# A change to a kernel

A Trainium2 kernel in Tile. Each change is traced through the code before it is run; then its result is given, and at the end why.

## The inputs

From the reference program:

~~~python
kernel_name = 'mk_conv_preact_d2_conv_nchw48_bc757a'
def setup_inputs(seed: int = 0):
    np.random.seed(seed)
    _w = jnp.asarray
    def _rec_inputs():
        import jax
        import jax.numpy as jnp
        _gk = jax.random.key(seed)
        x = -0.0004039 + 1 * jax.random.normal(jax.random.fold_in(_gk, 1), (32, 48, 64, 128), jnp.float32)
        return x
    x = _rec_inputs()
    def _L0_conv_setup():
        import jax, jax.numpy as jnp
        import numpy as np
        B, C, H, W = (32, 48, 64, 128)
        K = 5
        def _conv1d(x, w, b):
            y = jax.lax.conv_general_dilated(x, w, window_strides=(1,), padding=[(2, 2)], dimension_numbers=('NCH', 'OIH', 'NCH'))
            return y + b[None, :, None]
        key = jax.random.key(seed)
        ks = jax.random.split(key, 7)
        s = 0.02
        return {'x': jax.random.normal(ks[0], (B, C, H, W), dtype=jnp.float32), 'down_w': jax.random.normal(ks[1], (C, C, K), dtype=jnp.float32) * s, 'down_b': jax.random.normal(ks[2], (C,), dtype=jnp.float32) * s, 'right_w': jax.random.normal(ks[3], (C, C, K), dtype=jnp.float32) * s, 'right_b': jax.random.normal(ks[4], (C,), dtype=jnp.float32) * s, 'left_w': jax.random.normal(ks[5], (C, C, K), dtype=jnp.float32) * s, 'left_b': jax.random.normal(ks[6], (C,), dtype=jnp.float32) * s}
    _L0_conv_all = _L0_conv_setup()
    _L0_conv_in = {k: v for k, v in _L0_conv_all.items() if k in ('down_w', 'down_b', 'right_w', 'right_b', 'left_w', 'left_b', )}
    del _L0_conv_all
    def _L1_conv_setup():
        import jax, jax.numpy as jnp
        import numpy as np
        B, C, H, W = (32, 48, 64, 128)
        K = 5
        def _conv1d(x, w, b):
            y = jax.lax.conv_general_dilated(x, w, window_strides=(1,), padding=[(2, 2)], dimension_numbers=('NCH', 'OIH', 'NCH'))
            return y + b[None, :, None]
        key = jax.random.key(seed)
        ks = jax.random.split(key, 7)
        s = 0.02
        return {'x': jax.random.normal(ks[0], (B, C, H, W), dtype=jnp.float32), 'down_w': jax.random.normal(ks[1], (C, C, K), dtype=jnp.float32) * s, 'down_b': jax.random.normal(ks[2], (C,), dtype=jnp.float32) * s, 'right_w': jax.random.normal(ks[3], (C, C, K), dtype=jnp.float32) * s, 'right_b': jax.random.normal(ks[4], (C,), dtype=jnp.float32) * s, 'left_w': jax.random.normal(ks[5], (C, C, K), dtype=jnp.float32) * s, 'left_b': jax.random.normal(ks[6], (C,), dtype=jnp.float32) * s}
    _L1_conv_all = _L1_conv_setup()
    _L1_conv_in = {k: v for k, v in _L1_conv_all.items() if k in ('down_w', 'down_b', 'right_w', 'right_b', 'left_w', 'left_b', )}
    del _L1_conv_all
    return {
        "x": x,
        "L0_conv_down_w": _L0_conv_in["down_w"],
        "L0_conv_down_b": _L0_conv_in["down_b"],
        "L0_conv_right_w": _L0_conv_in["right_w"],
        "L0_conv_right_b": _L0_conv_in["right_b"],
        "L0_conv_left_w": _L0_conv_in["left_w"],
        "L0_conv_left_b": _L0_conv_in["left_b"],
        "L1_conv_down_w": _L1_conv_in["down_w"],
        "L1_conv_down_b": _L1_conv_in["down_b"],
        "L1_conv_right_w": _L1_conv_in["right_w"],
        "L1_conv_right_b": _L1_conv_in["right_b"],
        "L1_conv_left_w": _L1_conv_in["left_w"],
        "L1_conv_left_b": _L1_conv_in["left_b"],
    }
~~~

## The kernel

This version passes the check below. Parts that the changes do not touch are left out, as marked.

~~~python
from contextlib import ExitStack
import concourse.bass as bass
import concourse.tile as tile
from concourse import mybir
from concourse._compat import with_exitstack
F32 = mybir.dt.float32
AF = mybir.ActivationFunctionType
ALU = mybir.AluOpType
C = 48
ODD = 64
P = ODD + C
TAPS = 5
GROUPS = 16
GN_EPS = 1e-5
SIDES = (slice(0, C), slice(ODD, ODD + C))
GB = 8
E8 = 8
FULL = 128
NG = E8 * C // FULL
NQ = 4
LOAD = 16
DOWN, RIGHT, LEFT = range(3)
PIECES = (
# ... lines 24 to 34 left out
PRODUCTS = (
# ... lines 36 to 45 left out
BORDER = 2 * C
COLUMNS = {(0, 2, 1): BORDER, (2, 0, -1): BORDER, (0, 1, 0): FULL - C // 3}
# ... lines 48 to 56 left out
        at, to, n = mine[0]
# ... lines 58 to 65 left out
WEIGHT_RUNS = weight_runs()
PHASES = (
    ("rows", 0, 0),
    ("rows", 0, 1),
    ("cols", 0, 0),
    ("rows", 0, 2),
    ("rows", 0, 3),
    ("cols", 0, 1),
    ("rows", 1, 0),
    ("rows", 1, 1),
    ("rows", 1, 2),
    ("rows", 1, 3),
    ("cols", 1, 0),
    ("cols", 1, 1),
)
JOINED = (8, 9)
# ... lines 82 to 90 left out
):
    nc = tc.nc
    B, _, H, W = x.shape
    NK = W // E8
    NH = H // E8
    KQ = NK // NQ
    WQ = W // NQ
    N = NK * GB
    RUN = KQ * GB
    LINE = E8 * RUN
    UNIT = NH * LINE
    SLOT = 2 * NG * UNIT
    HALF = H // 2
    NGRP = B // GB
    BN = 512
    CHANNEL = H * W * GB
    PAD = 1024
    WEIGHTS = NG * NG * FULL
    PR = C * H // FULL
    NBN = PR * W // BN
    assert N == FULL and SLOT == NG * HALF * N and SLOT == 6 * UNIT
    assert GB * PR * W == 2 * SLOT and PR % E8 == 0
    cpool = ctx.enter_context(tc.tile_pool(name="cpool", bufs=1))
    stat_pool = ctx.enter_context(tc.tile_pool(name="stat", bufs=1))
    dram = ctx.enter_context(tc.tile_pool(name="dram", bufs=1, space=bass.MemoryType.DRAM))
    ps_step = ctx.enter_context(
        tc.tile_pool(name="ps_step", bufs=1, space=bass.MemoryType.PSUM)
    )
    ps_rows = ctx.enter_context(
        tc.tile_pool(name="ps_rows", bufs=1, space=bass.MemoryType.PSUM)
    )
    ps_stat = ctx.enter_context(
        tc.tile_pool(name="ps_stat", bufs=1, space=bass.MemoryType.PSUM)
    )
    def const(shape, name):
        return cpool.tile(shape, F32, tag=name, name=name)
    arena = const([FULL, 3 * SLOT + 4 * UNIT], "arena")
    slot = [arena[:, i * SLOT : (i + 1) * SLOT] for i in range(3)]
# ... lines 129 to 144 left out
    def kept(name):
        return [
            dram.tile([C, CHANNEL + PAD], F32, tag=f"{name}{g}", name=f"{name}{g}")[:, 0:CHANNEL]
            for g in range(NGRP)
        ]
    source = [
        [
            dram.tile([E8 * NQ, C, UNIT], F32, tag=f"xin{g}", name=f"xin{g}")
            if g
            else dram.tile([C, H, NQ, LINE], F32, tag=f"xin{g}", name=f"xin{g}")
            for g in range(NGRP)
        ],
        [
            dram.tile([NQ, NH, E8 * C, LINE], F32, tag=f"mid{g}", name=f"mid{g}")
# ... lines 159 to 162 left out
    taps = [
        [dram.tile([C, TAPS, C], F32, tag=f"taps{i}{j}", name=f"taps{i}{j}") for j in range(3)]
        for i in range(2)
    ]
    spill = [
        dram.tile([2 * NG, FULL, UNIT], F32, tag=f"spill{i}", name=f"spill{i}")
        for i in range(4)
    ]
    HELD = (2, 1, 0)
    held = {
        (j, half): dram.tile([NG, FULL, UNIT], F32, tag=f"held{j}{half}", name=f"held{j}{half}")
# ... lines 174 to 176 left out
    def by_row(t, e, h0, h1, q):
        t = t.rearrange("c (i q a e n) -> e a c i q n", i=E8, q=NQ, a=NH, e=E8)[e, h0 // E8]
        t = t[:, h0 % E8 : h0 % E8 + h1 - h0]
        return t.rearrange("c i q n -> c (i q) n") if q is None else t[:, :, q]
    def x_by_row(t, e, h0, h1):
        t = t.rearrange("(i q) c (a e n) -> e a c i q n", i=E8, a=NH, e=E8)[e, h0 // E8]
        return t[:, h0 % E8 : h0 % E8 + h1 - h0].rearrange("c i q n -> c (i q) n")
    def x_by_col(t, e, j):
        return t[e * NQ + j]
    def natural_row(t, e, h0, h1):
        return t.rearrange("c h q (e n) -> e c (h q) n", e=E8)[e, :, h0 * NQ : h1 * NQ]
    def natural_put(t, r):
        t = t.rearrange("c (a i) q n -> i (c a) (q n)", i=E8)[r % E8]
        return t.rearrange("(p r) n -> r p n", r=PR // E8)[r // E8]
    def natural_col(t, e, j):
        return t.rearrange("c (a i) q n -> i q c a n", i=E8)[e, j]
    def by_quarter(t, e, h0, h1, q):
        t = t[q].rearrange("a (i c) (e n) -> e c (a i) n", i=E8, e=E8)
        return t[e, :, h0:h1]
    def by_unit(t, o, j):
        at = [(o * FULL, 0, FULL)]
        if o == NG - 1:
            at = [(6 * C, 0, 2 * C), (5 * C + C // 3, 2 * C, FULL)]
        t = t[j].rearrange("a m n -> m a n")
        return [(t[r : r + p1 - p0], p0, p1) for r, p0, p1 in at]
    def by_line(t):
        return t.rearrange("p (a n) -> p a n", a=NH)
    def x_put(t, r):
        t = t.rearrange("(i q) c (a n) -> i (c a) q n", i=E8, a=NH)[r % E8]
        return t.rearrange("(p r) q n -> r p q n", r=PR // E8)[r // E8]
    def by_col(t, e, j):
        return t.rearrange("c (i q n) -> i q c n", i=E8, q=NQ)[e, j]
    def dma(dst, src, queue=None):
        (queue or nc.sync).dma_start(dst, src)
# ... lines 211 to 213 left out
    def in_order(fn, *args):
        traced = nc.cur_bb.bb.instructions
        n = len(traced)
        fn(*args)
        for ins in traced[n:]:
            if ins.engine in tail:
                tc.add_manual_dep(
# ... lines 221 to 227 left out
            if ins.engine in queues and "DMA" in ins.opcode:
                if fn in together and "queue" in tail:
                    tc.add_manual_dep(
# ... lines 231 to 239 left out
    def pieces(o):
        return [(e, c0, c1, p0) for e, c0, c1, g, p0 in PIECES if g == o]
    coeffs = {}
    def slots(k):
        return (0, 1, 2) if k % 2 == 0 else (2, 1, 0)
    def load_weights(key: str, layer: int, way: int, dma=dma):
        t = taps[layer][way]
        for j in range(TAPS):
            d, si = divmod(TAPS - 1 - j, 2)
            dma(t[:, j], w[SIDES[si], layer, way, d, SIDES[0]])
        nc.gpsimd.memset(wt[key], 0.0)
        for c0, c1, i, p0, at, to, n in WEIGHT_RUNS:
            dma(
                wt[key][p0 : p0 + c1 - c0, i, to : to + n],
                t[c0:c1].rearrange("c k m -> c (k m)")[:, at : at + n],
            )
    def sided(t):
        return t.rearrange("(c s) n -> s c n", s=2)
    def blocks(t, n):
        nc.vector.memset(t, 1.0 / E8)
        for base, step in ((0, 1), (E8 - 1, -1)):
            nc.gpsimd.affine_select(
                t,
                t,
                pattern=[[-step * E8, GROUPS], [0, n]],
                compare_op=ALU.is_ge,
                fill=0.0,
                base=base,
                channel_multiplier=step,
            )
    def load_row_masks():
        for e, c0, c1, o, p0 in PIECES:
            dma(mask_in[p0 : p0 + c1 - c0, o], mask[c0:c1, SIDES[0]])
    def make_masks():
        blocks(mask_x.rearrange("p (g n) -> p g n", g=GROUPS), E8)
        each = mask_in[:, 0]
        blocks(each.rearrange("p (g n) -> p g n", g=GROUPS), C // GROUPS)
        for e, c0, c1, o, p0 in PIECES:
            nc.gpsimd.tensor_copy(maskp[:, o, p0 : p0 + c1 - c0], each[:, c0:c1])
    def spread_row_masks():
        by = C // GROUPS
        for n in range(E8):
            nc.gpsimd.tensor_scalar(
                mask_r.rearrange("p o (g n) -> p n o g", n=E8)[:, n],
                mask_in.rearrange("p o (g n) -> p n o g", n=by)[:, 0],
                2.0 / E8,
                None,
                ALU.mult,
            )
    def stat_tile(shape, name, key):
        return stat_pool.tile(shape, F32, tag=name, name=f"{name}_{key}")
    def scaling(key, layer, g, averages, masks, slack=0):
        n = len(masks)
        yield from averages(key, slack)
        mean_p, var_p = averages.result
        pool = nc.gpsimd
        def average(ps, *terms):
            for k, rhs in enumerate(terms):
                for i in range(n):
                    nc.tensor.matmul(
                        ps,
                        masks[i],
                        rhs[:, i],
                        start=k == 0 and i == 0,
                        stop=k == len(terms) - 1 and i == n - 1,
                    )
        def expand(ps, *terms):
            for o in range(NG):
                for k, rhs in enumerate(terms):
                    nc.tensor.matmul(
                        ps[:, o], maskp[:, o], rhs, start=k == 0, stop=k == len(terms) - 1
                    )
        def small(name):
            return stat_tile([FULL, NG, GB], name, key)
        ps = ps_stat.tile([FULL, 2 * NG + 2, GB], F32, tag="ps_stat", name=f"ps_{key}")
        average(ps[:, 0], mean_p)
        yield
        scale, offset = (
            stat_pool.tile(
# ... lines 319 to 325 left out
        dev = spare[:, 0:n]
        if not slack:
            far = ps[:, 1 + NG : 2 + NG]
            nc.vector.tensor_tensor(far, mean_p, ps[:, 0:1], ALU.subtract)
# ... lines 330 to 398 left out
    class InputStats:
        def __init__(self, key, nv):
            self.nv = nv
            self.mv = stat_tile([FULL, 1, GB, 2], "mv_x", key)
            if nv:
                self.st = stat_tile([FULL, nv, NBN * 6], "bn", key)
            if nv < GB:
                self.sum, self.neg, self.dev2 = (
                    stat_tile([FULL, GB, NBN], f"{n}_x", key)[:, nv:] for n in ("sum", "neg", "dev2")
                )
        def take(self, i, nat, b):
            for n in range(nat.shape[-1] // BN):
                at = slice(6 * (i + n), 6 * (i + n + 1))
                nc.vector.bn_stats(self.st[:, b, at], nat[:, b, n * BN : (n + 1) * BN])
        def aggregate(self, b):
            nc.vector.bn_aggr(self.mv[:, 0, b], self.st[:, b])
        def take_others(self, i, nat):
            k = nat.shape[-1] // BN
            for square in (False, True):
                for b in range(self.nv, GB):
                    for n in range(k):
# ... lines 420 to 429 left out
                        else:
# ... lines 431 to 435 left out
                            )
                if not square:
                    at = slice(i, i + k)
                    nc.scalar.mul(self.neg[:, :, at], self.sum[:, :, at], -1.0 / BN)
# ... lines 440 to 465 left out
    class ResultStatsV:
        def __init__(self, key):
            self.st = stat_tile([FULL, NG * GB, NQ * 6], "bn", key)
        def take(self, j, g, nat, b):
            view = nat.rearrange("p (n b) -> p b n", b=GB)
            nc.vector.bn_stats(self.st[:, g * GB + b, 6 * j : 6 * (j + 1)], view[:, b])
        def __call__(self, key, slack):
            mv = stat_tile([FULL, NG, GB, 2], "mv_r", key)
            for g in range(NG):
                for b in range(GB):
                    nc.vector.bn_aggr(mv[:, g, b], self.st[:, g * GB + b])
                yield
            self.result = mv[:, :, :, 0], mv[:, :, :, 1]
    class ResultStatsA:
        def __init__(self, key):
            self.sum, self.neg, self.dev2 = (
                stat_tile([FULL, NG * GB, NQ], n, key) for n in ("sum", "neg", "dev2")
            )
        def take(self, j, g, nat):
            n = UNIT // GB
            view = nat.rearrange("p (n b) -> p b n", b=GB)
            at = slice(g * GB, (g + 1) * GB)
            for b in range(GB):
                i = g * GB + b
                nc.scalar.activation(
                    junk[:, 0:n], view[:, b], AF.Identity, accum_out=self.sum[:, i, j : j + 1]
                )
            nc.scalar.mul(self.neg[:, at, j], self.sum[:, at, j], -1.0 / n)
            for b in range(GB):
                i = g * GB + b
                nc.scalar.activation(
                    junk[:, 0:n],
                    view[:, b],
                    AF.Square,
                    bias=self.neg[:, i, j : j + 1],
                    accum_out=self.dev2[:, i, j : j + 1],
                )
        def __call__(self, key, slack):
# ... lines 504 to 523 left out
            self.result = tuple(t.rearrange("p (g b) -> p g b", g=NG) for t in (mean, var))
    x_masks = [mask_x]
    r_masks = [mask_r[:, g] for g in range(NG)]
    def flat(b):
        return x[b].rearrange("c h w -> (c h w)").rearrange("(p m) -> p m", p=FULL)
    def take_in(g, r0, nat):
        n = nat.shape[-1] // W
        src = x[g * GB : (g + 1) * GB].rearrange("b c h w -> b (c h w)")
        src = src.rearrange("b (p m) -> p b m", p=FULL)
        dma(nat, src[:, :, r0 * W : (r0 + n) * W])
    def permute(nat, r0, perm, engines):
        rows = perm.shape[-1] // (W * GB)
        src = nat.rearrange("p b (r q k e) -> p r q e k b", q=NQ, k=KQ, e=E8)
        dst = perm.rearrange("p (r q e k b) -> p r q e k b", r=rows, q=NQ, e=E8, b=GB)
        for i in range(rows * NQ):
            r, q = divmod(i, NQ)
            eng = engines[i * len(engines) // (rows * NQ)]
            copy = eng.copy if eng is nc.scalar else eng.tensor_copy
            copy(dst[:, r, q], src[:, r0 + r, q])
    def put_out(g, r, perm):
        n = perm.shape[-1] // (W * GB)
        for i in range(n):
            one = perm[:, i * W * GB : (i + 1) * W * GB]
            if g:
                dma(x_put(source[0][g], r + i), one.rearrange("p (q n) -> p q n", q=NQ))
            else:
                dma(natural_put(source[0][g], r + i), one)
    def row_views(k):
        return [slot[i].rearrange("p (o h n) -> p o h n", o=NG, h=HALF) for i in slots(k)]
    def place(k, h):
        first = k
        while first in JOINED:
            first -= 1
        since = k - first
        turned = (since + 1) // 2 % 2 if h < HALF else since % 2
        c = h % HALF // E8
        return HALF // E8 - 1 - c if turned else c
    def rows_at(k, h0, h1):
        places = sorted(place(k, h) for h in range(h0, h1, E8))
        at = places[0] * E8 + h0 % E8
        assert h0 // HALF == (h1 - 1) // HALF and places[-1] - places[0] == len(places) - 1
        return row_views(k)[h0 // HALF][:, :, at : at + h1 - h0]
    def row(k, h):
        return rows_at(k, h, h + 1)[:, :, 0]
    def move_rows(k, h0, h1, to_dram, q=None):
        _, layer, g = PHASES[k]
        t = (ups if to_dram else source)[layer][g]
        for h in range(h0, h1, E8):
            end = min(h1, h + E8)
            view = rows_at(k, h, end)
            for o in range(NG):
                for e, c0, c1, p0 in pieces(o):
                    here = view[p0 : p0 + c1 - c0, o]
                    if to_dram:
                        there = by_row(t, e, h, end, q)[c0:c1]
                    else:
                        there = (x_by_row if g else natural_row)(t, e, h, end)[c0:c1]
                    if q is None:
                        here = here.rearrange("p h (q n) -> p (h q) n", q=NQ)
                    else:
                        here = here[:, :, q * RUN : (q + 1) * RUN]
                    if to_dram:
                        dma(there, here)
                    else:
                        dma(here, there)
    def take_rows(k, h0, h1, o):
        _, layer, g = PHASES[k]
        turned = h1 - h0 > E8 and place(k, h0) > place(k, h0 + E8)
        if turned:
            for h in range(h0, h1, E8):
                take_rows(k, h, h + E8, o)
            return
        view = rows_at(k, h0, h1)
        for e, c0, c1, p0 in pieces(o):
            here = view[p0 : p0 + c1 - c0, o]
            for q in range(NQ):
                dma(
                    here[:, :, q * RUN : (q + 1) * RUN],
                    by_quarter(source[layer][g], e, h0, h1, q)[c0:c1],
                )
    def scale_rows(k, h0, h1, groups=range(NG)):
        _, layer, g = PHASES[k]
        scale, offset = coeffs[layer, g]
        view = rows_at(k, h0, h1).rearrange("p o h (k b) -> p o b h k", b=GB)
        for o in groups:
            for b in range(GB):
                args = view[:, o, b], scale[:, o, b : b + 1], offset[:, o, b : b + 1]
                nc.scalar.activation(
                    args[0], args[0], AF.Identity, bias=args[2], scale=args[1]
                )
    def scale_at_once(k, h0, h1, eng, o0=0, o1=NG):
        _, layer, g = PHASES[k]
        view = rows_at(k, h0, h1)[:, o0:o1]
        view = view.rearrange("p o h (k b) -> p o (h k) b", b=GB)
        for t, op in zip(coeffs[layer, g], (ALU.mult, ALU.add)):
            t = t[:, o0:o1].unsqueeze(2).to_broadcast([FULL, o1 - o0, (h1 - h0) * NK, GB])
            eng.tensor_tensor(view, view, t, op)
    UNITS = [(g, half) for g in range(NG) for half in range(2)]
    def quarter(k, j):
        return slot[slots(k)[j % 3]].rearrange("p (o s n) -> p s o n", s=2, o=NG)
    def load_unit(k, j, i, a0=0, a1=NH, e0=0, e1=E8, queue=None):
        _, layer, pair = PHASES[k]
        o, half = UNITS[i]
        part = slice(a0 * LINE, a1 * LINE)
        for e, c0, c1, p0 in pieces(o):
            if not e0 <= e < e1:
                continue
            dma(
                quarter(k, j)[p0 : p0 + c1 - c0, half, o, part],
                by_col(ups[layer][2 * pair + half], e, j)[c0:c1, part],
                queue,
            )
    turns = [0]
    def send_row(k, h, wanted):
        here = row(k - 1, h)
        for e, c0, c1, o, p0 in PIECES:
            if e not in wanted:
                continue
            for i, d0, d1, to, q0 in PIECES:
                a, b = max(c0, d0), min(c1, d1)
                if i != h or a >= b:
                    continue
                turns[0] += 1
                dma(
                    quarter(k, 0)[q0 + a - d0 : q0 + b - d0, 1, to, e * RUN : (e + 1) * RUN],
                    here[p0 + a - c0 : p0 + b - c0, o, 0:RUN],
                    nc.scalar if turns[0] % 2 else nc.sync,
                )
    def send_rest(k, wanted):
        for e in wanted:
            for h in range(E8 - 1, -1, -1):
                send_row(k, h, (e,))
    together += [send_row, send_rest]
    def hold_queue(k):
        nc.scalar.copy(junk[:, BN - 1 :], quarter(k, 0)[:, 0, 0, RUN : RUN + 1])
    def spill_unit(k, i, back):
        _, layer, pair = PHASES[k]
        o, half = UNITS[i]
        here, there = quarter(k, 0)[:, half, o], spill[2 * layer + pair][i]
        if back:
            dma(here, there)
        else:
            dma(there, here)
    def load_residual(k, j, i, nat):
        _, layer, pair = PHASES[k]
        o, half = UNITS[i]
        t = source[layer][2 * pair + half]
        if layer:
            for there, p0, p1 in by_unit(t, o, j):
                dma(by_line(nat)[p0:p1], there, nc.scalar)
        else:
            for e, c0, c1, p0 in pieces(o):
                here = nat[p0 : p0 + c1 - c0]
                if pair or half:
                    dma(here, x_by_col(t, e, j)[c0:c1])
                else:
                    dma(by_line(here), natural_col(t, e, j)[c0:c1])
    def add_residual(k, j, i, nat, eng=nc.gpsimd):
        o, half = UNITS[i]
        unit = quarter(k, j)[:, half, o]
        eng.tensor_tensor(unit, unit, nat, ALU.add)
    def keep_result(k, j, i):
        _, layer, pair = PHASES[k]
        o, half = UNITS[i]
        for there, p0, p1 in by_unit(source[1][2 * pair + half], o, j):
            dma(there, by_line(quarter(k, j)[:, half, o])[p0:p1])
    def by_image(t):
        return t.rearrange("p (a e k b) -> p a b k e", a=NH, e=E8, b=GB)
    def by_w(t):
        return t.rearrange("p (a b k e) -> p a b k e", a=NH, b=GB, e=E8)
    def permute_unit(k, j, i, perm, engines):
        o, half = UNITS[i]
        src = by_image(quarter(k, j)[:, half, o])
        for a in range(NH):
            eng = engines[a % len(engines)]
            copy = eng.copy if eng is nc.scalar else eng.tensor_copy
            copy(by_w(perm)[:, a], src[:, a])
    def in_output(j, g, e):
        t = out[g * GB : (g + 1) * GB].rearrange("b c (a e) w -> e (c a) b w", e=E8)
        return t[e, :, :, j * WQ : (j + 1) * WQ]
    def store_result(k, j, i, perm):
        pair = PHASES[k][2]
        o, half = UNITS[i]
        for n, (e, c0, c1, p0) in enumerate(pieces(o)):
            dst = in_output(j, 2 * pair + half, e)[c0 * NH : c1 * NH]
            src = perm[p0 : p0 + c1 - c0].rearrange("p (a b n) -> p a b n", a=NH, b=GB)
            queue = nc.scalar if n % 2 and k == len(PHASES) - 1 else nc.sync
            dma(dst.rearrange("(c a) b n -> c a b n", a=NH), src, queue)
    def hold_result(j, i, perm):
        o, half = UNITS[i]
        dma(held[j, half][o], perm, nc.scalar)
    def let_result(j, half, e):
        src = held[j, half].rearrange("o p (a b n) -> (o p a) b n", a=NH, b=GB)
        for n, c0, c1, g, p0 in PIECES:
            if n == e:
                at = (g * FULL + p0) * NH
                dma(in_output(j, half, e)[c0 * NH : c1 * NH], src[at : at + (c1 - c0) * NH])
    def step(key, weights, b_at, src, inp, dst, whole, part):
        ps = [
            ps_step.tile([FULL, 2 * N], F32, tag=f"step{o}", name=f"step{o}_{key}")
# ... lines 724 to 727 left out
        for i, o, s in PRODUCTS:
# ... lines 729 to 738 left out
            if seen[o] == left[o]:
# ... lines 740 to 742 left out
                if isinstance(term, tuple):
                    todo = [(to[:, c], sums[:, c], term[c]) for c in range(len(term))]
                for to, sums, term in todo:
                    nc.vector.scalar_tensor_tensor(
                        to, sums, bd[:, o, layer, way : way + 1], term, ALU.add, ALU.add
                    )
    def row_step(k, h, prev, inp, name):
        _, layer, g = PHASES[k]
        def part(t, s):
            return t[:, max(0, s) * GB : N + min(0, s) * GB]
# ... lines 753 to 762 left out
    def beside(a, b):
        shift = b.offset - a.offset
        assert a.ap == b.ap and shift > 0
        return bass.AP(a.tensor, a.offset, [a.ap[0], (shift, 2), *a.ap[1:]])
    def two_row_step(ku, hu, kd, hd):
        _, layer, g = PHASES[ku]
        first = slots(ku)[0] < slots(kd)[0]
        def both(u, d, o):
            return beside(*((u[:, o], d[:, o]) if first else (d[:, o], u[:, o])))
        def inp(o):
            if hu:
                return both(row(ku, hu - 1), row(kd, hd), o)
            pair = last.rearrange("p (o n) -> p o n", o=NG)[:, o], row(kd, hd)[:, o]
            return pair if first else pair[::-1]
        def part(t, s):
            return t[:, :, max(0, s) * GB : N + min(0, s) * GB]
        step(
            f"{layer}{g}u{hu}d{hd}",
            wt[f"down{layer}"],
            (layer, DOWN),
            lambda i: both(row(ku, hu + 1), row(kd, hd - 1), i),
            inp,
            lambda o: both(row(ku, hu), row(kd, hd), o),
            lambda ps: ps.rearrange("p (c n) -> p c n", c=2),
            part,
        )
    def col_step(k, way, v0, v1):
        _, layer, pair = PHASES[k]
        def col(v):
            kb, e = divmod(v, E8)
            j, kk = divmod(kb, KQ)
            view = slot[slots(k)[j % 3]].rearrange(
                "p (o m e k b) -> p o e k m b", o=NG, e=E8, k=KQ, b=GB
            )
            return lambda o: view[:, o, e, kk]
        def part(t, s):
            t = t.rearrange("p (s a) b -> p s a b", s=2)
            return t[:, :, max(0, s) : NH + min(0, s)] if s else t
        step(
            f"{layer}{pair}{'drl'[way]}{v1}",
            wt["right" if way == RIGHT else "left"],
            (layer, way),
            col(v0),
            col(v1),
            col(v1),
            lambda ps: ps[:, 0:N].rearrange("p (m b) -> p m b", b=GB),
            part,
        )
    def scans(k):
        if PHASES[k][0] == "rows":
            if k not in JOINED:
                for h in range(1, H):
                    yield 1, lambda h=h: row_step(k, h, row(k, h - 1), row(k, h), "d")
            end = last.rearrange("p (o n) -> p o n", o=NG)
            for h in range(H - 2, -1, -1):
                if k + 1 in JOINED:
                    yield 2, lambda h=h: two_row_step(k, h, k + 1, H - 1 - h)
                else:
                    yield 1, lambda h=h: row_step(
                        k, h, row(k, h + 1), row(k, h - 1) if h else end, "u"
                    )
        else:
            for v in range(1, W):
                yield 1, lambda v=v: col_step(k, RIGHT, v - 1, v)
            for v in range(W - 2, -1, -1):
                yield 1, lambda v=v: col_step(k, LEFT, v + 1, v)
    agenda = []
    def at(t, fn, *args):
        agenda.append((t, len(agenda), fn, args))
    def spread(t, gen, every):
        def go(t):
            if next(gen, "end") != "end":
                at(t + every, go, t + every)
                agenda.sort(key=lambda a: a[:2])
        at(t, go, t)
    def plan_input(g, times, work, lag, nats, perms):
        stats = InputStats(f"x{g}", 0)
        rows = nats[0].shape[-1] // W
        ahead, pieces_of = len(nats), rows * W // BN
        per = rows * W * GB // perms[0].shape[-1]
        for j, t in enumerate(times):
            nat = nats[j % ahead]
            if j == 0 and g > 1:
                at(t - 7, take_in, g, 0, nat)
            for i in range(per):
                perm, r = perms[i % len(perms)], i * rows // per
                at(t + i * work / per, permute, nat, r, perm, [nc.gpsimd])
                at(t + i * work / per + 4, put_out, g, rows * j + r, perm)
            at(t + lag, stats.take_others, pieces_of * j, nat)
            if j + ahead < len(times):
                free = t + 7
                at(free, take_in, g, rows * (j + ahead), nat)
        spread(t + work + lag + (0, 2, 40, 32)[g], scaling(f"x{g}", 0, g, stats, x_masks, (0, 0, 8, 8)[g]), 1)
    def plan_rows(k, t0, prev):
        down, up = (2 if k in JOINED else 1), (2 if k + 1 in JOINED else 1)
        t_up = t0 + down * (H - 1)
        if k == 1:
            ahead, scaled = (-34, -18, -3, 12), (-12, -2, 17, 33)
        elif prev == "cols":
            ahead, scaled = (-28, -12, 4, 20), (-13, 3, 19, 35)
        else:
            ahead, scaled = (-54, -43, 0, 11), (-22, -8, 16, 30)
        if k in JOINED:
            for i in range(H // E8):
                h, t = i * E8, t0 + 2 * i * E8
                for o in range(NG):
                    at(t - 34 + 2 * o, take_rows, k, h, h + E8, o)
                at(t - 17, scale_rows, k, h, h + E8)
        elif k:
            for i in range(4):
                if PHASES[k][1]:
                    for o in range(NG):
                        t = t0 + ahead[i] - 2 + 3 * o
                        at(t, take_rows, k, i * LOAD, (i + 1) * LOAD, o)
                else:
                    at(t0 + ahead[i], move_rows, k, i * LOAD, (i + 1) * LOAD, False)
                at(t0 + scaled[i], scale_rows, k, i * LOAD, (i + 1) * LOAD)
        cuts = list(range(0, H + 1, E8))
        following = PHASES[k + 1][0] == "cols"
        seam = following and follows(k + 1)
        if seam:
            cuts = cuts[2:]
            end = t_up + up * (H - 1)
            at(end - E8, move_rows, k, E8, 2 * E8, True, 0)
            for h in range(E8 - 1, -1, -1):
                at(end - h, send_row, k + 1, h, range(0, E8 // 2))
            at(end, send_rest, k + 1, range(E8 // 2, E8))
            for q in range(1, NQ):
                at(end + 0.1 if q == 1 else end + 1.6, move_rows, k, 0, 2 * E8, True, q)
        for h0, h1 in zip(cuts, cuts[1:]):
            t = t_up + up * (H - 1 - h0)
            if k == 0:
                t += 16 if h0 >= HALF else 68
            elif up == 2:
                t += 1
            elif not following:
                t = t_up + 29 + 5 * (H - h1) / E8 + (34 if h1 <= HALF else 0)
            at(t, move_rows, k, h0, h1, True)
        at(
            t_up,
            nc.gpsimd.tensor_copy,
            last.rearrange("p (o n) -> p o n", o=NG),
            row(k, H - 1),
        )
    def follows(k):
        _, layer, pair = PHASES[k]
        return PHASES[k - 1] == ("rows", layer, 2 * pair + 1)
    def plan_cols(k, t0, prev):
        _, layer, pair = PHASES[k]
        n = 2 * NG
        after = prev == "cols"
        if follows(k):
            at(t0 + 1.2, hold_queue, k)
        for i in range(n):
            if follows(k) and UNITS[i][1] == 1:
                other = nc.gpsimd
                at(t0 - 31 + i, load_unit, k, 0, i, 4, NH, 0, E8, other)
                at(t0 - 13 + i, load_unit, k, 0, i, 2, 4, 0, E8, other)
                at(t0 - 6 + i / n, load_unit, k, 0, i, 1, 2, 0, E8, other)
            else:
                early = 30 if after else 46 if k == 2 else 58 if k - 1 in JOINED else 70
                at(t0 - early + 2 * i, load_unit, k, 0, i)
            if follows(k):
                queue = nc.sync if UNITS[i][1] else nc.scalar
                at(t0 + 1.5, load_unit, k, 1, i, 0, NH, 0, E8, queue)
            else:
                at(t0 + (3 if after else -24 + 2 * i), load_unit, k, 1, i)
            at(t0 + (38 if after else 8) + 2 * i, load_unit, k, 2, i)
            at(t0 + 33 + 2 * i, spill_unit, k, i, False)
            at(t0 + 50 + 2 * i, load_unit, k, 3, i)
        final = k == len(PHASES) - 1
        left = t0 + W - 1
        end = left + W - 1
        for i in range(n):
            t = left + 64 + 2 * i if layer == 0 else left + 39.5 + 4.5 * i
            at(t, spill_unit, k, i, True)
        units = []
        for n_done, j in enumerate((3, 2, 1, 0)):
            first, every = left + 34 + 32 * n_done, 4.5
            if j == 0 and PHASES[k + 1 if not final else k][0] == "rows":
                first, every = end + 29, 6
            units += [(first + every * i, j, i) for i in range(n)]
        stats = None
        if layer == 0:
            stats = ResultStatsV(f"r{2 * pair}"), ResultStatsA(f"r{2 * pair + 1}")
        tiles = [stage[:, i] for i in range(4)]
        if layer:
            tiles += spare_tiles[0 : 2 if final else 1]
        n = len(tiles)
        direct = [u for u in units if not (final and u[1] == 0)]
        for u, (t, j, i) in enumerate(direct):
            nat = tiles[u % n]
            o, half = UNITS[i]
            if u < n:
                at(left + 16, load_residual, k, j, i, nat)
            if layer == 0:
                if u >= n:
                    at(max(direct[u - n][0] + 3, t - 21), load_residual, k, j, i, nat)
                at(t, add_residual, k, j, i, nat)
                at(t + 4, keep_result, k, j, i)
                unit = quarter(k, j)[:, half, o]
                if half == 0:
                    for b in range(GB):
                        at(t + 5 + b, stats[0].take, j, o, unit, b)
                else:
                    at(t + 1, stats[1].take, j, o, unit)
            else:
                at(t, add_residual, k, j, i, nat)
                at(t + 2.5, permute_unit, k, j, i, nat, (nc.gpsimd, nc.scalar, nc.scalar))
                if final or j not in HELD:
                    at(t + 4.5, store_result, k, j, i, nat)
                else:
                    at(t + 4.5, hold_result, j, i, nat)
                if final and j == 1:
                    at(t + 4.7, load_residual, k, 0, i, last_tiles(k)[i])
                if u >= 2 and u - 2 + n < len(direct):
                    at(t + 4.6, load_residual, k, *direct[u - 2 + n][1:], tiles[(u - 2) % n])
        if layer == 0:
            t = units[-1][0] + 14
            g = 2 * pair
            spread(t, scaling(f"r{g}", 1, g, stats[0], r_masks, 8), 1)
            spread(t + 20, scaling(f"r{g + 1}", 1, g + 1, stats[1], r_masks, 8), 1)
        if layer:
            at(left + 10, nc.scalar.copy, junk[:, BN - 1 :], quarter(k, 3)[:, 0, 0, RUN - 1 : RUN])
        if layer and not final:
            todo = [(j, half, e) for j in HELD for half in range(2) for e in range(E8)]
            for n, what in enumerate(todo):
                at(end + 63 + 1.9 * n, let_result, *what)
        if final:
            at(end + 4, last_results, k)
    def last_tiles(k):
        s = slot[slots(k)[2]].rearrange("p (i n) -> p i n", i=2 * NG)
        return [s[:, i] for i in range(2 * NG)]
    def last_results(k):
        for i, nat in enumerate(last_tiles(k)):
            perm = (*(stage[:, n] for n in range(4)), *spare_tiles)[i]
            add_residual(k, 0, i, nat, nc.vector)
            permute_unit(k, 0, i, perm, (nc.scalar, nc.gpsimd, nc.vector))
            store_result(k, 0, i, perm)
    starts, end = [], 0
    for k, (kind, *_) in enumerate(PHASES):
        n = (H if kind == "rows" else W) - 1
        starts.append(end - 2 * n if k in JOINED else end)
        end = starts[-1] + (2 if k in JOINED else 1) * n + (2 if k + 1 in JOINED else 1) * n
    for k, (kind, layer, _) in enumerate(PHASES):
        (plan_rows if kind == "rows" else plan_cols)(k, starts[k], PHASES[k - 1][0])
    def wide_nat(i0, n):
        return arena[:, i0 : i0 + GB * n * W].rearrange("p (b m) -> p b m", b=GB)
    tiles = [stage[:, i] for i in range(4)]
    nats1 = [wide_nat(2 * SLOT + i * UNIT * 2, 4) for i in range(4)]
    plan_input(1, [starts[0] + 44 + 7.5 * j for j in range(6)], 5, 1, nats1, tiles[2:4])
    nats = [wide_nat(3 * SLOT, 4)]
    times = [starts[1] + 24 + 9.5 * j for j in range(6)]
    plan_input(2, times, 6, 6, nats, tiles[2:4])
    times = [starts[2] + 60 + 13.5 * j for j in range(6)]
    plan_input(3, times, 6, 6, nats, tiles[2:4])
    def more_weights(key, layer, way):
        load_weights(key, layer, way)
    at(starts[1] + 20, load_row_masks)
    at(starts[1] + 40, spread_row_masks)
    at(starts[1] + 50, more_weights, "right", 0, RIGHT)
    at(starts[1] + 54, more_weights, "left", 0, LEFT)
    at(starts[3] + 50, more_weights, "down1", 1, DOWN)
    at(starts[6] + 50, more_weights, "right", 1, RIGHT)
    at(starts[6] + 54, more_weights, "left", 1, LEFT)
    def first_group():
        def aside(dst, src):
            dma(dst, src, nc.scalar)
        shift = wt["left"].rearrange("p i n -> p (i n)")
        start = 7 * C // 3
        span = 2 * FULL + start - C // 3 - ODD
        SETS = ((0, C), (ODD, ODD + C))
        def selects(piece, s=0):
            e, c0, c1, o, p0 = piece
            at = s * (span + FULL)
            at += span if c0 and p0 else start - p0 + c0
            return shift[:, at : at + FULL]
        rows = PR // 2
        four = E8 // 2
        n = W * GB
        parts = [wide_nat(SLOT + i * SLOT, rows) for i in range(2)]
        top = wide_nat(3 * SLOT, four)
        turned = stage[:, 2:4].rearrange("p i n -> p (i n)").rearrange("p (r n) -> p r n", n=n)
        stats = InputStats("x0", GB)
        free = WEIGHTS + 2 * n
        zeros = early[:, free : free + NG * FULL + 6]
        free += NG * FULL + 6
        kernel = early[:, free : free + TAPS * C + 6]
        def load_kernel():
            nc.vector.memset(kernel, 0.0)
            nc.vector.memset(zeros, 0.0)
            for j in range(TAPS):
                d, si = divmod(TAPS - 1 - j, 2)
                to = kernel[0:C, j * C : (j + 1) * C]
                dma(to, w[SIDES[si], 0, DOWN, d, SIDES[0]], nc.scalar if j % 2 else nc.sync)
            dma(kernel[0:C, TAPS * C :], bias[0:C].rearrange("c l k -> c (l k)"), nc.scalar)
        def make_ident():
            nc.vector.memset(shift[:, 0 : 2 * (span + FULL)], 0.0)
            for s, (p0, p1) in enumerate(SETS):
                at = s * (span + FULL)
                whole, part = shift[:, at : at + span], shift[:, at + span : at + span + FULL]
                for t, base in ((whole, start), (part, 2 * C - C // 3)):
                    nc.gpsimd.affine_select(
                        t,
                        t,
                        pattern=[[1, t.shape[-1]]],
                        compare_op=ALU.not_equal,
                        fill=1.0,
                        base=p0 - base,
                        channel_multiplier=-1,
                    )
                other = slice(ODD, FULL) if p0 == 0 else slice(0, ODD)
                nc.gpsimd.memset(shift[other, at : at + span + FULL], 0.0)
                nc.gpsimd.memset(part[:, 0 : 2 * C], 0.0)
            for s, (p0, p1) in enumerate(SETS):
                at = s * (span + FULL)
                nc.gpsimd.affine_select(
                    shift[:, at : at + span + FULL],
                    shift[:, at : at + span + FULL],
                    pattern=[[0, span + FULL]],
                    compare_op=ALU.is_ge,
                    fill=0.0,
                    base=p1 - 1,
                    channel_multiplier=-1,
                )
        def place_kernel(i):
            ps = ps_rows.tile([FULL, BN], F32, tag=f"rows{i}", name=f"rows{i}")
            todo = [(selects(PIECES[0]), zeros, slice(0, NG * FULL + 6))]
            for piece in PIECES:
                e, c0, c1, o, p0 = piece
                if o == i:
# ... lines 1094 to 1100 left out
            for j, (lhs, rhs, to) in enumerate(todo):
                nc.tensor.matmul(ps[:, to], lhs, rhs, start=j == 0, stop=j == len(todo) - 1)
            nc.scalar.copy(wt["down0"][:, i], ps[:, 0 : NG * FULL])
            nc.scalar.copy(bd[:, i].rearrange("p l k -> p (l k)"), ps[:, NG * FULL :][:, 0:6])
        free = [
            row_views(0)[0][:, o, h : h + 8].rearrange("p h n -> p (h n)")
            for h in (8, 16, 24)
            for o in range(NG)
        ]
        free += [early[:, WEIGHTS + i * n : WEIGHTS + (i + 1) * n] for i in range(2)]
        free += [turned[:, r] for r in range(four)]
        order = [*range(0, 4), *range(8, 12), *range(4, 8), *range(16, 20)]
        order += [*range(12, 16), *range(20, 24)]
        free += [top.rearrange("p b m -> p (b m)")[:, r * n : (r + 1) * n] for r in range(four)]
        tiles = free + free[3:]
        put = [0]
        def put_rows(*engines):
            for eng in engines:
                r, perm = order[put[0]], tiles[put[0]]
                put[0] += 1
                permute(parts[r // rows], r % rows, perm, (eng,))
                put_out(0, r, perm)
        def rows_by_product(s, o):
            ps = ps_rows.tile([FULL, four * N], F32, tag=f"rows{o}", name=f"rows{o}_{s}")
            src = turned.rearrange("p r (q e n) -> p e r q n", q=NQ, e=E8)
            mine = [piece for piece in PIECES if piece[3] == o]
            for i, piece in enumerate(mine):
                nc.tensor.matmul(
# ... lines 1129 to 1131 left out
                    start=i == 0,
                    stop=i == len(mine) - 1,
                )
            nc.scalar.copy(
# ... lines 1136 to 1139 left out
        def scale_shared(h0, h1):
            scale_rows(0, h0, h1, range(1))
            for o in range(1, NG):
                scale_at_once(0, h0, h1, pool, o, o + 1)
# ... lines 1144 to 1151 left out
        for i in range(2):
            for b in range(GB):
                dma(parts[i][:, b], flat(b)[:, i * rows * W : (i + 1) * rows * W])
        nc.vector.memset(junk[:, BN - 1 :], 0.0)
        nc.scalar.activation(junk[:, BN - 1 :], junk[:, BN - 1 :], AF.Sqrt)
# ... lines 1157 to 1162 left out
        for b in range(GB):
            stats.take(0, parts[0], b)
        for o in range(NG):
            put_rows(pool, act)
# ... lines 1167 to 1170 left out
        for b in range(GB):
            stats.take(NBN // 2, parts[1], b)
            stats.aggregate(b)
        put_rows(act, pool, act)
        for _ in scaling("x0", 0, 0, stats, x_masks):
            pass
        scale_at_once(0, 0, 2, nc.vector)
# ... lines 1178 to 1182 left out
        for h in (12, 16, 20, 24, 32, 40, 48, 56):
            end = h + (four if h < 24 else E8)
            move_rows(0, h, end, False)
            if h < 40:
                scale_shared(h, end)
        take_in(1, 0, nats1[0])
    in_order(first_group)
    for h in (4, 6):
# ... lines 1191 to 1193 left out
    for j in range(1, 4):
        at(starts[0] + 22 + j, take_in, 1, 4 * j, nats1[j])
    at(starts[0] + 26, scale_at_once, 0, 48, 56, nc.gpsimd)
    at(starts[0] + 33, scale_at_once, 0, 56, 64, nc.gpsimd)
    agenda.sort(key=lambda a: a[:2])
    done = 0
    def catch_up(t):
        while agenda and agenda[0][0] <= t:
            _, _, fn, args = agenda.pop(0)
            in_order(fn, *args)
    for k in range(len(PHASES)):
        for units, one in scans(k):
            catch_up(done)
            in_order(one)
            done += units
    catch_up(float("inf"))
_WAYS = ("down", "right", "left")
# ... lines 1211 to 1225 left out
def _group_mask(np):
    group = np.full(P, -1)
    for s in SIDES:
        group[s] = np.arange(C) // (C // GROUPS)
    same = (group[:, None] == group[None, :]) & (group[:, None] >= 0)
    return np.where(same, np.float32(GROUPS / (2 * C)), np.float32(0))
def kernel(**inputs):
# ... lines 1233 to 1239 left out
    args = [
        nc.dram_tensor(name, a.shape, mybir.dt.from_np(a.dtype), kind="ExternalInput").ap()
        for name, a in arrays.items()
    ]
    args.append(nc.dram_tensor("out_0", x.shape, F32, kind="ExternalOutput").ap())
# ... lines 1245 to 1249 left out
~~~

## The check

Each version is built for the chip and then run in the instruction-level simulator with its race detector on. The run must end, and the outputs must be finite and agree with the reference within bounds. A version can fail by a data race, a semaphore race, a deadlock, NaN or inf, wrong values, a read of memory that it has not written, or a refusal by the build. The simulator fills memory that was never written with NaN and refuses most reads of bytes that still belong to an earlier tile. Tile gives a tile its slot at its first write; tiles of one tag take their slots in the order in which the code first writes them, while other ready work may be reordered; a deadlock over slots is found when the kernel is built. The race detector takes semaphore waits and drains, with what follows from them, as order. Queue order serves between TensorE's matmuls and transposes, except in the row-tile case below; on another engine it does not order a compute instruction's write after an earlier compute instruction's read, whatever the distance. It also counts as data races, when nothing orders them, two engines on one PSUM bank and 32-partition quadrant, reads included; two matmuls from different row tiles of one tiling mode into one bank and quadrant; and two Pool instructions in which different Q7 cores both read or both write the same 16 partitions, the cores being counted from each operand's start partition. A wait on an engine's compute instruction covers its earlier compute instructions. Most reads of SBUF or PSUM bytes last written under another tensor's name are refused, padding included.

## Change 1, to the kernel above

~~~diff
--- before.py
+++ after.py
@@ -604,7 +604,7 @@
     def scale_rows(k, h0, h1, groups=range(NG)):
         _, layer, g = PHASES[k]
         scale, offset = coeffs[layer, g]
-        view = rows_at(k, h0, h1).rearrange("p o h (k b) -> p o b h k", b=GB)
+        view = rows_at(k, h0, h1).rearrange("p o h (k b) -> p o b (h k)", b=GB)
         for o in groups:
             for b in range(GB):
                 args = view[:, o, b], scale[:, o, b : b + 1], offset[:, o, b : b + 1]
@@ -842,17 +842,17 @@
         per = rows * W * GB // perms[0].shape[-1]
         for j, t in enumerate(times):
             nat = nats[j % ahead]
-            if j == 0 and g > 1:
-                at(t - 7, take_in, g, 0, nat)
+            if g > 1:
+                at(t - 7, take_in, g, rows * j, nat)
             for i in range(per):
                 perm, r = perms[i % len(perms)], i * rows // per
                 at(t + i * work / per, permute, nat, r, perm, [nc.gpsimd])
                 at(t + i * work / per + 4, put_out, g, rows * j + r, perm)
             at(t + lag, stats.take_others, pieces_of * j, nat)
-            if j + ahead < len(times):
-                free = t + 7
-                at(free, take_in, g, rows * (j + ahead), nat)
-        spread(t + work + lag + (0, 2, 40, 32)[g], scaling(f"x{g}", 0, g, stats, x_masks, (0, 0, 8, 8)[g]), 1)
+            if g == 1 and j + ahead < len(times):
+                at(t + 7, take_in, g, rows * (j + ahead), nat)
+        t += work + lag + (0, 2, 2, 5)[g]
+        spread(t, scaling(f"x{g}", 0, g, stats, x_masks, (0, 0, 8, 0)[g]), 1)
     def plan_rows(k, t0, prev):
         down, up = (2 if k in JOINED else 1), (2 if k + 1 in JOINED else 1)
         t_up = t0 + down * (H - 1)
@@ -862,6 +862,8 @@
             ahead, scaled = (-28, -12, 4, 20), (-13, 3, 19, 35)
         else:
             ahead, scaled = (-54, -43, 0, 11), (-22, -8, 16, 30)
+            if not PHASES[k][1]:
+                ahead = (-46, -32, 0, 11)
         if k in JOINED:
             for i in range(H // E8):
                 h, t = i * E8, t0 + 2 * i * E8
@@ -940,7 +942,7 @@
         for n_done, j in enumerate((3, 2, 1, 0)):
             first, every = left + 34 + 32 * n_done, 4.5
             if j == 0 and PHASES[k + 1 if not final else k][0] == "rows":
-                first, every = end + 29, 6
+                first, every = (end + 29, 6) if pair else (first, 7)
             units += [(first + every * i, j, i) for i in range(n)]
         stats = None
         if layer == 0:
@@ -978,7 +980,7 @@
                 if u >= 2 and u - 2 + n < len(direct):
                     at(t + 4.6, load_residual, k, *direct[u - 2 + n][1:], tiles[(u - 2) % n])
         if layer == 0:
-            t = units[-1][0] + 14
+            t = units[-1][0] + (14 if pair else 70)
             g = 2 * pair
             spread(t, scaling(f"r{g}", 1, g, stats[0], r_masks, 8), 1)
             spread(t + 20, scaling(f"r{g + 1}", 1, g + 1, stats[1], r_masks, 8), 1)
@@ -1012,9 +1014,11 @@
     nats1 = [wide_nat(2 * SLOT + i * UNIT * 2, 4) for i in range(4)]
     plan_input(1, [starts[0] + 44 + 7.5 * j for j in range(6)], 5, 1, nats1, tiles[2:4])
     nats = [wide_nat(3 * SLOT, 4)]
-    times = [starts[1] + 24 + 9.5 * j for j in range(6)]
+    times = [starts[1] + 28 + 16 * j for j in range(3)]
+    times += [starts[2] + 60 + 13 * j for j in range(3)]
     plan_input(2, times, 6, 6, nats, tiles[2:4])
-    times = [starts[2] + 60 + 13.5 * j for j in range(6)]
+    times = [starts[2] + 106 + 13 * j for j in range(3)]
+    times += [starts[3] + 42 + 13 * j for j in range(3)]
     plan_input(3, times, 6, 6, nats, tiles[2:4])
     def more_weights(key, layer, way):
         load_weights(key, layer, way)
~~~

### Trace

**Step 1. The hunks, in order.**
- `scale_rows`: the view becomes `p o b (h k)`, one free dim instead of two. It touches slot rows in `arena`.
- `plan_input`: for g > 1 every `take_in` is issued at `t - 7`; g = 1 keeps its prefetch at `t + 7`. Scaling offsets become 2 and 5 for g = 2, 3, and slack for g = 3 becomes 0. It touches `nats`, the `*_x` stat tags and `coeffs`.
- `plan_rows`: `ahead = (-46, -32, 0, 11)` for layer 0 after rows, so k = 4. It touches slots 0 and 1.
- `plan_cols` units: j = 0 for pair 0 starts at `left + 130`, every 7. It touches slot 0 and `stage`.
- `plan_cols` scaling: 70 after the last unit instead of 14 for pair 0.
- `times` of inputs 2 and 3 are split in halves. They touch `stage` and `source[0][2..3]`.

**Step 2. Sizes and starts.** RUN = 32, LINE = 256, UNIT = 2048, SLOT = 12288. Starts are k0 0, k1 126, k2 252, k3 506, k4 632, k5 758, k6 1012. For k = 2, `left` = 379 and `end` = 506.

**Step 3. Can `(h k)` be merged?** In the slot view, h steps N = 128 elements and k steps GB = 8 with count 16; 16 * 8 = 128. The dims merge exactly, and slicing `at : at + h1 - h0` keeps the step. For 16 rows the view is [128, 256] with step 8. `scale_at_once` already merges the same pair. The same elements get the same scale and bias, in place, so values are unchanged. ACT reads and writes SBUF with [P,1] scale and bias, which is legal.

**Step 4. Times of the inputs.** g = 2: 154, 170, 186, 312, 325, 338. g = 3: 358, 371, 384, 548, 561, 574. Each `nat` is `wide_nat(3 * SLOT, 4)`, 4096 columns. These must be `stage[0..1]` if `stage` is the arena's tail; that definition is left out, but the size 3 SLOT + 4 UNIT fits it. Perms are `stage[2..3]`, and per = 4096/2048 = 2.

**Step 5. Is the single `nat` overwritten before its readers?**
- First trip: take 147, permutes 154 and 157, `take_others` 160, next take 163. That is clear.
- Middle trip: t = 312 has `take_others` at 318, and the next `take_in` is at 325 - 7 = 318, a tie. The agenda key is `(t, len(agenda))`; trip j appends `take_others` before trip j + 1 appends `take_in`, so the reader is traced first. All these values are exact.
- Trips 358/371 and 548/561 tie at 364 and 554 with the same result.
- Across inputs: last reader of g = 2 is 344 and the take of g = 3 is 351.

**Step 6. Do perms collide?** `put_out` for t = 338 comes at 342 and 345; g = 3 permutes first at 358. Within one input the spacing of 13 exceeds 4 + 3. No collision there.

**Step 7. `stage` against residuals of k = 2.** For t = 384 the last uses are 390 (`take_others`) and 391 (`put_out`). The residual loads start at `left + 16` = 395. At the far end, j = 0 units run at 509, 516, 523, 530, 537, 544 with tiles 2, 3, 0, 1, 2, 3. Tiles 0 and 1 are last read at 530, and `take_in` of g = 3 comes at 541. Tile 2 is last read at 537 and permute writes it at 548; tile 3 is last read at 544 and written at 551. Each `add_residual` is ahead of the overwrite.

**Step 8. Are the residual loads themselves in order?** u = 18 loads at max(486 + 3, 488) = 489, after u = 14's add at 486. u = 20 loads at 502, after 495. u = 23 loads at 523, after u = 19 at 516. These hold.

**Step 9. Is quarter 0 final at 509?** The LEFT scan of k = 2 ends with v = 0 at done = 505. `catch_up` runs 509 later, so the add uses the final result. `keep_result` reaches 548, and the last V statistic (i = 4, t = 537) reaches 549. Slot 0 is next overwritten by rows 0..15 of k = 4 at 632 - 46 = 586. k = 3 uses slots 2 and 1 for its rows, so it leaves slot 0 alone.

**Step 10. Is `source[0][2..3]` written before it is read?** g = 2 is complete at 345; k = 3 reads from 506 - 28 = 478. g = 3 is complete at 574 + 3 + 4 = 581; k = 4 reads at 586. The former -54 would give 578, which the hunk moves. The other loads are at 600, 632 and 643, each before its scaling at 610 (first), 624, 648 and 662.

**Step 11. Are the coefficients ready?** g = 2: scaling starts at 338 + 14 = 352, and is needed at 493. g = 3: 574 + 6 + 6 + 5 = 591, needed at 610, so 19 ticks at one yield per tick, slack 0. Input 1, also slack 0, starts at 81.5 + 5 + 1 + 2 = 89.5 and is needed at 114, a bound of 24 ticks. The yields sit in omitted parts of `scaling` and `__call__`, so 19 cannot be confirmed. A shortfall could fail the build on `coeffs[layer, g]`. No printed line shows one.

**Step 12. Stat tags with one buffer.** `sum_x`, `neg_x`, `dev2_x` serve x2 and x3. x3's first write comes at 364, while x2's scaling begins at 352 with slack 8, so its averages have about 12 ticks; before, they had 68. If a read of x2 is traced later, x3's write waits for the release, and a cycle needs that read to sit behind it in an order edge. The readers are in the omitted `__call__`, and nothing printed puts them past 364. During the gap from 193 to 305 no other code uses these tags, so the partial x2 sums survive; likewise x3's between 397 and 548.

**Step 13. Scaling overlaps.** r0 starts at 544 + 70 = 614 and r1 at 634, 20 apart as before. x3 must finish by 610 anyway, so it does not interleave with r0 on `ps_stat`. All lifetimes that precede reuse keep the same first-write order x2, x3, r0, r1. Layer-1 coefficients are first needed near 1012. `far` with slack 0 has only `ps` as a PSUM input, which meets the Trainium skill's limit of one PSUM tensor input for VectorE.

**Step 14. Weighing.** Buffer order, DRAM order and views all close on numbers. The riskiest new accesses are x3's `sum_x` write at 364 and the use of `coeffs[0, 3]` at 610; both depend on yield counts left out. The tie at 318, where the overwrite of `nat` is nearest, is closed by `agenda.append((t, len(agenda), fn, args))`. No printed line gives a fault, so the forecast is a pass, with deadlock over the stat slots or a build failure as the remaining risk.

Verdict before the run: it passes the check (chance of passing: 80 in 100).

### Result

The version passed the check. It also gave the right result on a Trainium2 chip.

## Why change 1 passed

A near version deadlocked:

~~~text
DeadlockException: Deadlock detected!
Tile ps_x3_11822 (needed by I-11823, InstMatmult from kernel.py::299) is waiting for a slot of tag 'ps_stat' of pool 'ps_stat' (bufs=1); all of that tag's slots are held by ps_r1_11705.
If the tiles on a line above must be live at the same time, raise bufs= for their tag or give some of them another tag.
  line 1249, in kernel: with tile.TileContext(nc) as tc:
~~~

From that version to this one:

~~~diff
--- before.py
+++ after.py
@@ -981,5 +981,5 @@
                     at(t + 4.6, load_residual, k, *direct[u - 2 + n][1:], tiles[(u - 2) % n])
         if layer == 0:
-            t = units[-1][0] + 14
+            t = units[-1][0] + (14 if pair else 70)
             g = 2 * pair
             spread(t, scaling(f"r{g}", 1, g, stats[0], r_masks, 8), 1)
~~~

The change could most easily have broken over the single slot of tag `ps_stat`. Change 1 moves x3's scaling to 574 + 6 + 6 + 5 = 591. Pair 0's last unit is now at 379 + 34 + 96 + 7 * 5 = 544.

In the near version `t = units[-1][0] + 14` starts r0 at 558 and r1 at 578. r1 is thus 13 ticks into its spread generator when x3 begins. The message names that pair: `ps_x3_11822` waits for the slot held by `ps_r1_11705`. Likely, r1's remaining uses were traced behind x3's first matmul and ordered after it, so the slot could not be freed. The edge code in `in_order` is only partly printed.

`(14 if pair else 70)` starts r0 at 614 and r1 at 634. `scale_rows` of k = 4 uses `coeffs[0, 3]` at 632 - 22 = 610, so x3's coefficients are traced by then, before r0 starts.

The kernel before the change kept 14 safely: x3 began at 379.5 + 6 + 6 + 32 = 423.5, r0 at 579 and r1 at 599. The message gives the one slot and its holder; that the traced uses of the two tiles interleave is inferred from the times. The near version gives no program; this version also gave the right result on a chip.

The trace in hindsight. Step 13 decided it: r0 at 614 and r1 at 634, with x3 needed by 610, are the numbers that separate the `ps_stat` tiles. It did not show that 14 would put r1 at 578, ahead of x3 at 591, and step 14 ranked other accesses as riskiest.

Step 12's "between 397 and 548" is narrower than the real gap. x3's `_x` tags are last written at 384 + 6 = 390 and next at 548 + 6 = 554, so its conclusion stands.

The result settles the doubts of steps 11 and 12: the 19 ticks suffice, and the x2 to x3 reuse of the `_x` tags builds. Both rested on left-out yields in `scaling` and `__call__`. Step 4 guessed that `nats` lie in `stage`.

To carry over. When a change reschedules generators that are spread over an agenda and share a bufs=1 tag, list the first write and the last use of each one's tile and check that no second generator first writes its tile while another still holds the slot.
